# A change to a kernel

A Trainium2 kernel in raw Bass for eight cores. Each change is traced through the code before it is run; then its result is given, and at the end why.

## The inputs

From the reference program:

~~~python
kernel_name = 'mk_vit_tower_cls_d2_tok_img512_r4_559c61'
~~~

The reference program's inputs, by name, type and shape, before any split over the cores:

~~~text
x: float32 [8, 32, 32, 29]
cls_tok: float32 [1, 1, 128]
L0_tok_W: float32 [29, 128]
L0_attn_Wq: float32 [128, 512]
L0_attn_Wk: float32 [128, 512]
L0_attn_Wv: float32 [128, 1024]
L0_attn_Wo: float32 [1024, 128]
L0_attn_bo: float32 [128]
L0_attn_gamma: float32 [128]
L0_attn_beta: float32 [128]
L0_ffn_W_q: float32 [128, 1024]
L0_ffn_keys: float32 [8, 64, 2, 64]
L0_ffn_down_embed: float32 [16384, 128]
L0_ffn_up_embed: float32 [16384, 128]
L1_attn_kernel: float32 [3, 128, 128]
L1_ffn_r_w1: float32 [128, 32]
L1_ffn_r_b1: float32 [32]
L1_ffn_r_w2: float32 [32, 3]
L1_ffn_r_b2: float32 [3]
L1_ffn_wq0: float32 [128, 128]
L1_ffn_wk0: float32 [128, 128]
L1_ffn_wv0: float32 [128, 128]
L1_ffn_wo0: float32 [128, 128]
L1_ffn_wq1: float32 [128, 128]
L1_ffn_wk1: float32 [128, 64]
L1_ffn_wv1: float32 [128, 64]
L1_ffn_wo1: float32 [128, 128]
L1_ffn_wq2: float32 [128, 128]
L1_ffn_wk2: float32 [128, 16]
L1_ffn_wv2: float32 [128, 16]
L1_ffn_wo2: float32 [128, 128]
~~~

## The kernel

This version passes the check below. Parts that the changes do not touch are left out, as marked.

~~~python
import math
from contextlib import ExitStack
import numpy as np
import concourse.bass as bass
from concourse import mybir
FP32 = mybir.dt.float32
I32 = mybir.dt.int32
FR = mybir.dt.float32r
ALU = mybir.AluOpType
ACT = mybir.ActivationFunctionType
AX = mybir.AxisListType.X
CORES = 8
IMAGES = 2
SEQ = 1025
F = 29
D = 128
H0, K0 = 8, 64
NE_HEADS, NKEYS, DKEY, TOPK = 8, 64, 64, 16
H1, K1 = 8, 16
KV_OPTS = (8, 4, 1)
RH = D // 4
T = 114
NT = 9
SP = T * NT
CH = 342
NC = SP // CH
LAST = SEQ - (NT - 1) * T
BANK = 512
RUN = [TOPK // (i + 1) for i in range(TOPK)]
START = [sum(RUN[:i]) for i in range(TOPK)]
NCAND = sum(RUN)
SINGLES = next(i for i in range(TOPK) if RUN[i] == 1)
REMOVED = -3.0e38
UNITS = H0 * NT
CHUNKS = H0 * NC
STREAM = IMAGES * UNITS
ALL_CHUNKS = IMAGES * CHUNKS
RANK0 = 2048
LN_EPS = 1e-5
POST_EPS = 1e-6
MASKED = -1.0e9
PHASE = 3 * H0
PAIRS = STREAM // 6
STATS_SLOT = 1
RSTD_SLOT = STATS_SLOT + NT
NORM_SLOT = 22
TOKENS_SLOT = 33
SETUP_SLOTS = (25, 26, 28, 29, 31, 32)
OWN_KEYS = ((0, 1, 2, 3), (4, 5, 7, 8), (10, 11, 13, 14))
PEER_KEYS = 56
PEER_VALUES = 59
HIDDEN_STEP = 3
TOKENS_STEP = 1
LAST_SLOTS = 12
GELU_SLOT = 101
OWN_WEIGHTS = 126
OWN_WEIGHTS_T = (127, 128, 129)
OWN_EXPERTS = (130, 132, 133)
OWN_ADDS = (131, 133, 134)
OWN_RSTD = 135
OWN_NORM = (140, 141, 142)
OWN_TOKENS = (141, 142, 143)
STAGED = 3
GROUPS = IMAGES * NC
GROUPS_IN = 4
LOOKS_IN = 3 * GROUPS_IN
TILES = IMAGES * NT
POST_STEPS = 31
def block_of(cc):
    return cc // CHUNKS, cc % CHUNKS // H0, cc % H0
def post_slot(g):
    return PHASE * (g + 1) + 7
def look_slot(g):
    return post_slot(g) + 12
def tile_slot(lt):
    return look_slot(lt // 3) + 8 * (lt % 3)
def post_steps(slot, place):
    found = []
    for g in range(GROUPS - 1):
        k = 3 * (slot - post_slot(g)) + place
        found += [(g, k)] if 0 <= k < POST_STEPS else []
    return found
LOOK_AT = (2, 3, 4, 5, 6, 7, 9, 10, 11, 12, 14, 18)
POOL_AT = (7, 8, 13, 15)
SCALED = 12
def look_steps(slot):
    return [(lt, step) for lt in range(LOOKS_IN) for step in range(len(LOOK_AT)) if tile_slot(lt) + LOOK_AT[step] == slot]
def pool_steps(slot):
    return [(lt, step) for step in (3, 2, 0, 1) for lt in range(LOOKS_IN) if tile_slot(lt) + POOL_AT[step] == slot]
def look_exps(slot):
    return [lt for lt in range(LOOKS_IN) if slot == tile_slot(lt) + 9]
def lookahead_jobs():
    jobs = [(-1, 0, "k", 0, c) for c in range(NC)] + [(-1, 0, "q", 0, 0)] + [(-1, 0, "m", 0, c) for c in range(4)]
    for s in range(STREAM + LAST_SLOTS):
        if s % 3 == 0 and 0 <= s // 3 - 3 < ALL_CHUNKS:
            jobs.append((s, 0, "o", 0, s // 3 - 3))
        for p, slots in enumerate(OWN_KEYS):
            if s in slots[:NC]:
                jobs.append((s, 0, "k", p + 1, slots.index(s)))
            if s == slots[NC]:
                jobs.append((s, 0, "q", p + 1, 0))
        if s % 6 == 1 and 4 <= s // 6 + 1 < PAIRS:
            jobs.append((s, 0, "q", s // 6 + 1, 0))
        if s % 6 in (2, 4, 5) and 0 <= (s - PEER_KEYS) // 6 < 4:
            jobs.append((s, 0, "k", 4 + (s - PEER_KEYS) // 6, (2, 4, 5).index(s % 6)))
        if s < PHASE:
            jobs.append((s, 2, "v", s // 3, s % 3))
        if s % 3 != 1 and 0 <= s - PEER_VALUES < 3 * PHASE // 2:
            m = 2 * ((s - PEER_VALUES) // 3) + (s - PEER_VALUES) % 3
            jobs.append((s, 2, "v", H0 + m // 3, m % 3))
        if s in SETUP_SLOTS:
            jobs.append((s, 2, "w", 0, SETUP_SLOTS.index(s)))
        if 0 <= s - TOKENS_SLOT < NC:
            jobs.append((s, 2, "t", 0, s - TOKENS_SLOT))
        for g in range(GROUPS - 1):
            if s == look_slot(g) - 1:
                jobs.append((s, 2, "x", 0, g))
            if s == look_slot(g) + 1 and g < GROUPS_IN:
                jobs.append((s, 2, "d", 0, g))
        for kind, slots in (("e", OWN_WEIGHTS_T), ("u", OWN_EXPERTS), ("y", OWN_TOKENS)):
            if s in slots:
                jobs.append((s, 2, kind, 0, slots.index(s)))
        jobs += [(s, 2, "s", 0, 2 * lt + side) for lt in range(LOOKS_IN + 1) for side in range(2)
                 if s == tile_slot(lt) + 3 * side]
    return jobs
JOBS = lookahead_jobs()
FIRST_JOBS = sum(job[0] < 0 for job in JOBS)
def maxima(stage):
    p, c = stage // NC, stage % NC
    return [("max", g * NT + t, part) for g in (2 * p, 2 * p + 1) for t in range(3 * c, 3 * c + 3) for part in range(NC)]
def shift(stage, n):
    return [("shift", 2 * (stage // NC) + n, stage % NC)] if stage < STAGES2 else []
def slot_items(m):
    stages = [maxima(stage) for stage in range(STAGES2)] + [[], []]
    items = []
    if m < 0:
        for k, item in enumerate(stages[0]):
            items += [item] + ([("v", k // 6, 0)] if k % 6 == 5 else [])
        ahead = stages[1][:AHEAD]
        return items + ahead[:2] + shift(0, 0) + ahead[2:3] + shift(0, 1) + ahead[3:]
    stage, r = m // NT, m % NT
    if m < QUADS:
        own = stages[stage + 1][AHEAD + 2 * r:AHEAD + 2 * r + 2] if r < 7 else stages[stage + 2][2 * r - 14:2 * r - 12]
        items += [("score", 2 * m, 0)] + own[:1] + [("score", 2 * m + 1, 0)]
        items += (shift(stage + 1, 1) if r == 8 else []) + own[1:]
    if 1 <= m <= QUADS:
        items += [("values", m - 1, 0)]
    items += shift(stage + 1, 0) if r == 7 else []
    items += [("sum", n, 0) for n in range(STAGES2) if m == min(NT * (n + 1) + 2, QUADS + 1)]
    items += [("norm", n, 0) for n in range(STAGES2) if m == min(NT * (n + 1) + 3, QUADS + 1)]
    return items + [("out", c, 0) for c in range(NC) if m == min(NT * (NC + c + 1) + 4, QUADS + 1)]
AHEAD = 4
STAGES2 = 2 * NC
PASS1 = 4 * NT * 2
QUADS = 2 * NC * NT
PLAN = [item for m in range(-1, QUADS + 2) for item in slot_items(m)]
PAIRED = [item for item in PLAN if item[0] in ("max", "score")]
RING = [item for item in PLAN if item[0] not in ("max", "score", "values")]
BUILDS = [(kind, g, c) for g in range(4) for kind in "qk" for c in range(NC)]
BUILD_BANKS = 5
def through_ring(*item):
    return 1 + RING.index(item)
def paired_before(k, kind):
    return sum(item[0] == kind for item in PAIRED[:k])
def pair_banks(*item):
    return 2 * (PAIRED.index(item) % 3)
def jobs_at(slot, place):
    return [i for i, job in enumerate(JOBS) if job[:2] == (slot, place)]
def is_pair(job):
    return job[2] in "kq"
def pairs_before(i):
    return sum(is_pair(job) for job in JOBS[:i])
def projections_before(i):
    return sum(job[2] in "kqv" for job in JOBS[:i])
def job_of(kind, n, c):
    return next(i for i in range(len(JOBS)) if JOBS[i][2:] == (kind, n, c))
def moves_of(i):
    return 4 if JOBS[i][2] == "k" else 8
def moved_through(i):
    n = pairs_before(i)
    return 16 * sum(moves_of(k) for k in range(i + 1) if is_pair(JOBS[k]) and (n - pairs_before(k)) % STAGED == 0)
def job_bank(i):
    return i if i < FIRST_JOBS else 7
def vit_kernel(nc, x, cls_tok, W, Wq, Wk, Wv, Wo, bo, gamma, beta, W_q, keys, down, up, qkv,
               r_w1, r_b1, r_w2, r_b2, wq, wk, wv, wo, pe, out):
    ctx = ExitStack()
    with ctx:
        def sb(name, shape, dt=FP32):
            return ctx.enter_context(nc.sbuf_tensor(name, shape, dt))
        def signal(name):
            return ctx.enter_context(nc.semaphore(name))
        ps = ctx.enter_context(nc.psum_tensor("ps", [128, 8 * BANK], FP32))
        def banks(first, n, p, w):
            return ps[0:p, first * BANK:(first + n) * BANK].rearrange("p (n w) -> p n w", n=n)[:, :, 0:w]
        ident = sb("ident", [128, 128])
        sum_row = sb("sum_row", [128, 128])
        marks = sb("marks", [128, 3, 2, K1])
        mark = sb("mark", [128, 3])
        q_sign = sb("q_sign", [128, 1])
        k_sign = sb("k_sign", [128, 1])
        ones1 = sb("ones1", [1, 128])
        rank_i = sb("rank_i", [T, NT], I32)
        rank = sb("rank", [T, NT])
        base_ = sb("base", [128, NT, D])
        base = base_[0:T, :, :]
        w_tok = sb("w_tok", [F, D])
        w_k0 = sb("w_k0", [D, H0 * K0])
        w_q0 = sb("w_q0", [D, H0 * K0])
        w_vo = sb("w_vo", [D, H0, D])
        w_o0 = sb("w_o0", [D, H0, D])
        bo_t = sb("bo_t", [T, D])
        gamma_t = sb("gamma_t", [T, D])
        beta_t = sb("beta_t", [T, D])
        w_sim = sb("w_sim", [D, 2 * NE_HEADS * NKEYS])
        w_down = sb("w_down", [D, NCAND])
        w_up = sb("w_up", [NCAND, D])
        w_a1 = sb("w_a1", [D, 3, D])
        rw1 = sb("rw1", [D, RH])
        rb1 = sb("rb1", [RH, 1])
        rw2 = sb("rw2", [RH, 3])
# ... lines 221 to 232 left out
        wo_sel = sb("wo_sel", [128, 2, D])
# ... lines 234 to 262 left out
        def place(name, word, shape, dt=FP32):
            word = (word + 7) // 8 * 8
            words = (math.prod(shape[1:]) + 7) // 8 * 8
            assert word + words <= arena_words
            return nc.alloc_sbuf_tensor_at(name, shape, dt, offset=arena + 4 * word), word + words
# ... lines 268 to 286 left out
        p2 = big[0:T, o:o + 8 * CH].rearrange("p (r j q) -> p r j q", r=4, j=2)
        o = max(o + 8 * CH, 2 * SP + NT * D + 4 * SP)
        q_even, o = place("q_even", o, [T, 4, SP], FR)
        q_odd = nc.alloc_sbuf_tensor_at("q_odd", [T, 4, SP], FR, offset=nc.lookup_mloc(rings).addr)
# ... lines 291 to 309 left out
        def prob_of(n):
            return prob[:, n % 4, :, :]
# ... lines 312 to 327 left out
        STAGES = ("first", "lookup", "second", "argmin", "last")
# ... lines 329 to 401 left out
        ring_ps = signal("ring_ps")
        ring_read = signal("ring_read")
        max_ps = signal("max_ps")
        max_read = signal("max_read")
# ... lines 406 to 415 left out
        dve_seq = signal("dve_seq")
# ... lines 417 to 421 left out
        NLOAD = [0]
        NLATE = [0]
        LOOKS = 2 * LOOKS_IN
        block = ctx.enter_context(nc.Block())
        @block.sync
        def _(sp):
# ... lines 428 to 430 left out
            def load_image(b):
                xb = xs[b, :, :]
                sp.dma_start(xin[1:T, 0, :], xb[0:T - 1, :]).then_inc(x_loaded, 16)
                sp.dma_start(xin[:, 1:NT - 1, :], xb[T - 1:T * (NT - 1) - 1, :]
                             .rearrange("(t p) f -> p t f", p=T)).then_inc(x_loaded, 16)
                sp.dma_start(xin[0:LAST, NT - 1, :], xb[T * (NT - 1) - 1:SEQ - 1, :]).then_inc(x_loaded, 16)
# ... lines 437 to 440 left out
            def load(dst, src):
                NLOAD[0] += 16
                sp.dma_start(dst, src).then_inc(loaded, 16)
# ... lines 444 to 447 left out
            def load_late(dst, src):
                NLATE[0] += 16
                sp.dma_start(dst, src).then_inc(late_loaded, 16)
# ... lines 451 to 468 left out
            def move(i, dst, src, from_rows):
                n = pairs_before(i) % STAGED
                sp.dma_start(dst.bitcast(FP32), src[from_rows, n, :].bitcast(FP32)).then_inc(moved[n], 16)
            def move_keys(i, pair, c):
                if pair >= 4:
                    sp.wait_ge(score_ps, 2 * PHASE + 6 * (pair - 4) + 6)
                for j, rows in enumerate((low, high)):
                    to = (2 * pair % H0 + j, slice(CH * c, CH * (c + 1)))
                    move(i, k_all[low, to[0], to[1]], pair_high, rows)
                    move(i, k_all[high, to[0], to[1]], pair_rest, rows)
            def move_queries(i, pair):
                if pair >= 2:
                    sp.wait_ge(score_ps, 6 * (pair - 1))
                for j, rows in enumerate((low, high)):
                    for half in (low, high):
                        move(i, q_high[half, 2 * (pair % 2) + j, :], pair_high, rows)
                        move(i, q_rest[half, 2 * (pair % 2) + j, :], pair_rest, rows)
# ... lines 486 to 492 left out
            def load_routes():
                sp.wait_ge(routes_free, 1)
                for i, nkv in enumerate(KV_OPTS):
                    sp.dma_start(w_all[:, i, 0:D], wq[i]).then_inc(routes_loaded, 16)
                    for hh in range(H1):
                        kv = hh * nkv // H1
                        for first, w in ((D, wk), (2 * D, wv)):
                            sp.dma_start(w_all[:, i, first + K1 * hh:first + K1 * (hh + 1)],
                                         w[i][:, kv * K1:(kv + 1) * K1]).then_inc(routes_loaded, 16)
                        sp.dma_start(wo_all[32 * (hh % 4):32 * (hh % 4) + K1, i, hh // 4, :],
                                     wo[i][hh * K1:(hh + 1) * K1, :]).then_inc(routes_loaded, 16)
            def finish():
                for c in range(NC):
                    first, end = 3 * c, min(3 * c + 3, NT - 1)
                    sp.wait_ge(ring_read, through_ring("out", c, 0))
                    sp.dma_start(out[T * first:T * end, :].rearrange("(t p) d -> p t d", p=T),
                                 y[:, first:end, :]).then_inc(stored, 16)
                sp.dma_start(out[T * (NT - 1):SEQ, :], y[0:LAST, NT - 1, :]).then_inc(stored, 16)
# ... lines 511 to 513 left out
        ROUTE_LOADS = 16 * len(KV_OPTS) * (1 + 3 * H1)
        @block.gpsimd
        def _(pool):
# ... lines 517 to 536 left out
            def link(ins):
                done[0] += 1
                ins.then_inc(pool_seq, 1)
                pool.wait_ge(pool_seq, done[0])
# ... lines 541 to 559 left out
            def weigh(n):
                pool.wait_ge(marked, n + 1)
                pool.wait_ge(cexp_done, n + 1)
                marks_, w = left[:, n % 2, :, :], prob_of(n)
                link(nc.gpsimd.tensor_scalar(marks_, marks_, REMOVED, None, ALU.is_equal))
                nc.gpsimd.tensor_tensor(w, w, marks_, ALU.mult).then_inc(weighed, 1)
            def normalise_weights(n):
                pool.wait_ge(wsum_ready, n + 1)
                w = prob_of(n)
                over = look_over[:, n % 2, :].rearrange("p (g a) -> p g a", a=1)
                nc.gpsimd.tensor_tensor(w, w, over.broadcast_to([T, NE_HEADS, NCAND]),
                                        ALU.mult).then_inc(wnorm_ready, 1)
            def add_values(cc):
                image, c, _ = block_of(cc)
                sum_ = (xn if image else y)[:, 3 * c:3 * c + 3, :]
                pool.wait_ge(y_added, SCALED)
                pool.wait_ge(values_copied, cc - SCALED + 1)
                nc.gpsimd.tensor_tensor(sum_, sum_, value_sb, ALU.add).then_inc(values_added, 1)
            def stream():
                for s in range(STREAM + LAST_SLOTS + 8):
                    cc = s // 3 - 3
                    if s % 3 == 0 and SCALED <= cc < ALL_CHUNKS:
                        add_values(cc)
                    for lt, step in pool_steps(s):
                        if step < 2:
                            candidates(lt, (step,))
                        elif step == 2:
                            weigh(lt)
                        else:
                            normalise_weights(lt)
# ... lines 590 to 615 left out
            for k in range(2):
                pool.wait_ge(rs_part, k + 1)
                nc.gpsimd.partition_all_reduce(small[0:T, 4 + k:5 + k], small[0:T, 2 + k:3 + k], T,
                                               bass.bass_isa.ReduceOp.max).then_inc(rs_all, 1)
        @block.scalar
        def _(act):
            def copy(dst, src):
                return nc.scalar.activation(dst, src, ACT.Copy)
            def normed_T(k, dst, first):
                act.wait_ge(xnT_ps[k], 1)
                copy(dst[:].rearrange("p (c w) -> p c w", c=NC), banks(first, 3, D, CH)).then_inc(xnT_ready[k], 1)
            def summed_T(k, n):
                act.wait_ge(xnT_ps[k], 1)
                last_ = CH * (NC - 1)
                nc.scalar.activation(xnT[:, 0:last_].rearrange("p (c w) -> p c w", c=NC - 1), banks(0, NC - 1, D, CH),
                                     ACT.Copy, accum_out=token_sums[:, n, 0:1]).then_inc(xnT_ready[k], 1)
                nc.scalar.activation(xnT[:, last_:SEQ], ps[:, (NC - 1) * BANK:(NC - 1) * BANK + SEQ - last_],
                                     ACT.Copy, accum_out=token_sums[:, n, 1:2])
                copy(xnT[:, SEQ:SP], ps[:, (NC - 1) * BANK + SEQ - last_:(NC - 1) * BANK + CH]).then_inc(xnT_ready[k], 1)
            def patches(n):
                act.wait_ge(xT_ps, n)
                copy(xinT.rearrange("p (c w) -> p c w", c=NC), banks(0, 3, F, CH)).then_inc(xT_ready, 1)
            def sims_out(n):
                act.wait_ge(sim_ps, n + 1)
                if n >= 2:
                    act.wait_ge(top_ready, n - 1)
                copy(sims[:, n % 2, :], ps[0:T, 7 * BANK:8 * BANK]).then_inc(sim_sb, 1)
            def look_exp(n):
                act.wait_ge(logit_ready, n + 1)
                nc.scalar.activation(prob_of(n), prob_of(n), ACT.Exp).then_inc(cexp_done, 1)
            def look_hidden(g):
                act.wait_ge(hexp_ps, g + 1)
                tiles = hexp[:, g // NC, 3 * (g % NC):3 * (g % NC) + 3, :]
                copy(tiles.rearrange("p t c -> p (t c)"),
                     ps[0:T, 7 * BANK:7 * BANK + 3 * NCAND]).then_inc(hidden_sb, 1)
            def look_tokens(g):
                act.wait_ge(tokens_ps, NC + g + 1)
                c = g % NC
                copy(xnT_look[:, CH * c:CH * (c + 1)], ps[:, 7 * BANK:7 * BANK + CH]).then_inc(tokens_sb, 1)
            def gelu(n):
                act.wait_ge(hidden_sb, NC * (n + 1))
                nc.scalar.activation(hexp[:, n, :, :], hexp[:, n, :, :], ACT.Gelu).then_inc(gelu_done, 1)
            def weights_T(n):
                act.wait_ge(wexpT_ps, n)
                copy(wexpT.rearrange("p (c w) -> p c w", c=NC), banks(3, 3, NCAND, CH)).then_inc(wexpT_sb, 1)
            def stream():
                def values_out(cc):
                    at = 3 * cc % UNITS
                    act.wait_ge(over_sums_ready, cc - SCALED + 1)
                    act.wait_ge(oproj_done, cc + 1)
                    if cc > SCALED:
                        act.wait_ge(values_added, cc - SCALED)
                    for j in range(3):
                        last = nc.scalar.activation(value_sb[:, j, :], ps[0:T, 7 * BANK + j * D:7 * BANK + (j + 1) * D],
                                                    ACT.Copy, scale=rrec[:, at + j:at + j + 1])
                    last.then_inc(values_copied, 1)
# ... lines 672 to 764 left out
            def second_projections():
                act.wait_ge(q1_ps, 1)
                nc.scalar.activation(q1T.rearrange("p (c w) -> p c w", c=NC), banks(0, 3, D, CH),
                                     ACT.Copy, scale=0.125).then_inc(q1_act, 1)
                act.wait_ge(q1_ps, 2)
                copy(k1T.rearrange("p (c w) -> p c w", c=NC), banks(3, 3, D, CH)).then_inc(k1_ready, 1)
                act.wait_ge(q1_ps, 3)
                copy(v1.rearrange("p (c j) d -> p c (j d)", c=NC), banks(0, 3, T, 3 * D)).then_inc(q1_act, 1)
# ... lines 773 to 815 left out
            def result_chunk(gc):
                g, c = gc // NC, gc % NC
                act.wait_ge(pv3_quad, (gc + 1) * NT)
                copy(o2T[:, g, CH * c:CH * (c + 1)], ps[:, 6 * BANK:6 * BANK + CH]).then_inc(o3_sb, 1)
            def routed_attention():
                for m in range(QUADS + 1):
                    if m < QUADS:
                        kk = LAST if m % NT == NT - 1 else T
                        for n in (2 * m, 2 * m + 1):
                            act.wait_ge(s3_ps, n + 1)
                            if n >= 4:
                                act.wait_ge(pv3_quad, n // 2 - 1)
                            nc.scalar.activation(p2[0:kk, n % 4, :, :], banks(pair_banks("score", n, 0), 2, kk, CH),
                                                 ACT.Exp).then_inc(p3_ready, 1)
                    if m > 0 and m % NT == 0:
                        result_chunk(m // NT - 1)
            def load(dst, src):
                NLOAD[0] += 16
                act.dma_start(dst, src).then_inc(loaded, 16)
# ... lines 835 to 852 left out
        def _(dve):
# ... lines 854 to 862 left out
            def link(ins):
                done[0] += 1
                ins.then_inc(dve_seq, 1)
                dve.wait_ge(dve_seq, done[0])
            def stats_of(src):
                for t in range(NT):
                    last = nc.vector.bn_stats(stats[:, t, :], src[:, t, :])
                link(last)
            RSTD_STEPS = 12
            def counted(ins):
                done[0] += 1
                ins.then_inc(dve_seq, 1)
                return done[0]
# ... lines 876 to 891 left out
            def rstd(eps):
                for step in range(RSTD_STEPS):
                    link(rstd_step(step, eps))
            def rstd_of(src, eps):
                stats_of(src)
                rstd(eps)
            def normalise(dst, src, first=0, end=NT):
                for t in range(first, end):
                    last = nc.vector.tensor_scalar(dst[:, t, :], src[:, t, :], mv[:, t, 0:1],
                                                   rst[:, 0, t:t + 1], ALU.subtract, ALU.mult)
                return last
            def over_tiles(v):
                return v[:].rearrange("p (a n) -> p a n", a=1).broadcast_to([T, NT, D])
            def wide(v):
                return v[:].rearrange("p (c j) d -> p c (j d)", c=NC)
            def row_max(first, dst):
                return nc.vector.tensor_reduce(dst, ps[0:T, first:first + SEQ], axis=AX, op=ALU.max, negate=True)
            def beside_stream(s):
                if 0 <= s - STATS_SLOT < NT:
# ... lines 911 to 970 left out
                def of(v):
                    return v[:, first:end, :]
                def thrice(v):
                    return v[:].rearrange("p (a n) -> p a n", a=1).broadcast_to([T, 3, D])
# ... lines 975 to 1003 left out
            def stream():
                dve.wait_ge(loaded, NLOAD[0])
                nc.vector.tensor_tensor(y[:], xn[:], over_tiles(bo_t), ALU.add)
                def rest(i):
                    n = pairs_before(i) % STAGED
                    dve.wait_ge(high_done, projections_before(i) + 1)
                    nc.vector.tensor_tensor(pair_rest[:, n, :], ps[:, job_bank(i) * BANK:job_bank(i) * BANK + CH],
                                            pair_high[:, n, :].bitcast(FP32), ALU.subtract).then_inc(rest_done, 1)
# ... lines 1012 to 1014 left out
                for s in range(STREAM + LAST_SLOTS):
# ... lines 1016 to 1043 left out
                    if s < STREAM:
# ... lines 1045 to 1049 left out
                        nc.vector.tensor_tensor_reduce(
                            out=mring[:, s % 3, 0:SEQ], in0=ring[:, s % 2, 0:SEQ], in1=mring[:, s % 3, 0:SEQ],
                            scale=-1.0 / math.sqrt(K0), scalar=3.0e38, op0=ALU.add, op1=ALU.min,
                            accum_out=rowmax[:, s % UNITS:s % UNITS + 1]).then_inc(masked, 1)
                    for g, k in post_steps(s, 2):
                        post_step(g, k)
                    own_step(s, 2)
            def best_of_side(n, half):
                src = sims[:, n % 2, :].rearrange("p (g k) -> p g k", k=NKEYS)
                tt = top[:, n // 2 % 2, n % 2, :, :]
                if half == 0:
                    dve.wait_ge(sim_sb, n + 1)
                    for g in range(NE_HEADS):
                        last = nc.vector.max(tt[:, g, 0:8], src[:, g, :])
                    link(last)
                elif half == 1:
# ... lines 1066 to 1068 left out
                else:
                    for g in range(NE_HEADS):
                        last = nc.vector.max(tt[:, g, 8:16], src[:, g, :])
                    last.then_inc(top_ready, 1)
            def best_of_tile(t):
                after = [0, 0]
                for half in range(3):
                    for side in range(2):
# ... lines 1077 to 1083 left out
                        for g in range(NE_HEADS):
                            if half == 1:
                                last = nc.vector.match_replace(src[:, g, :], tt[:, g, 0:8], src[:, g, :], REMOVED)
                            else:
                                places = slice(4 * half, 4 * half + 8)
                                last = nc.vector.max(tt[:, g, places], src[:, g, :])
                        if half == 2:
                            last.then_inc(top_ready, 1)
# ... lines 1092 to 1095 left out
            def mark_best(n, step):
# ... lines 1097 to 1101 left out
                for g in range(NE_HEADS):
                    if step % 2 == 0:
                        last = nc.vector.max(best[:, n % 2, g, places], src[:, g, :])
                    else:
                        last = nc.vector.match_replace(left[:, n % 2, g, :], best[:, n % 2, g, places],
# ... lines 1107 to 1111 left out
            def weight_sums(n):
                dve.wait_ge(weighed, n + 1)
                link(nc.vector.reduce_sum(look_sum[:, n % 2, :], prob_of(n), axis=AX))
                nc.vector.reciprocal(look_over[:, n % 2, :], look_sum[:, n % 2, :]).then_inc(wsum_ready, 1)
            def over_heads(n):
                dve.wait_ge(wnorm_ready, n + 1)
                nc.vector.reduce_sum(wexp[:, n // NT, n % NT, :], prob_of(n).rearrange("p h c -> p c h"),
                                     axis=AX).then_inc(heads_added, 1)
            def look_step(n, step):
                if step < 6:
                    best_of_side(2 * n + step // 3, step % 3)
                elif step < 10:
                    mark_best(n, step - 6)
                elif step == 10:
                    weight_sums(n)
                else:
                    over_heads(n)
            def expert_weights(n):
                dve.wait_ge(gelu_done, n)
                dve.wait_ge(heads_added, n * NT)
                nc.vector.tensor_tensor(wexp[:, n - 1, :, :], wexp[:, n - 1, :, :], hexp[:, n - 1, :, :],
                                        ALU.mult).then_inc(wexp_ready, 1)
            def attend_max(s):
                dve.wait_ge(s1_ps, s + 1)
                row_max(0, rowmax[:, s:s + 1]).then_inc(s1_max, 1)
            def last_post_steps():
                best_of_tile(LOOKS_IN)
                for k in range(POST_STEPS):
                    post_step(GROUPS - 1, k)
                    if k == 8:
                        attend_max(0)
                    if 14 <= k < 30 and k % 4 == 2:
                        mark_best(LOOKS_IN, k // 4 - 3)
# ... lines 1145 to 1164 left out
            def both_cases():
                dve.wait_ge(p1T_ps, NT)
                dve.wait_ge(o1_read, NT)
                whole = both[:]
                link(nc.vector.tensor_tensor(whole, h[:], y[:], ALU.add))
                rstd_of(whole, LN_EPS)
                nc.vector.tensor_copy(mv_y[:], mv[:])
                link(nc.vector.tensor_copy(rst_y[:], rst[:, 0:1, :]))
            def select_case(keep):
                mean, rs = mv[:, :, 0], rst[:, 0, :]
                drop = small[0:T, 30:30 + NT]
                link(nc.vector.tensor_scalar(drop, keep, -1.0, 1.0, ALU.mult, ALU.add))
                nc.vector.tensor_tensor(mv_h[:, :, 0], mv_h[:, :, 0], drop, ALU.mult)
                nc.vector.tensor_tensor(rst_h[:, 0, :], rst_h[:, 0, :], drop, ALU.mult)
                nc.vector.tensor_tensor(mean, mv_y[:, :, 0], keep, ALU.mult)
                link(nc.vector.tensor_tensor(rs, rst_y[:, 0, :], keep, ALU.mult))
                nc.vector.tensor_tensor(mean, mean, mv_h[:, :, 0], ALU.add)
                link(nc.vector.tensor_tensor(rs, rs, rst_h[:, 0, :], ALU.add))
# ... lines 1183 to 1194 left out
                link(nc.vector.tensor_scalar(rs[0:LAST, NT - 1:NT], ps[0:LAST, 7 * BANK + NT - 1:7 * BANK + NT],
                                             -1.0, None, ALU.mult))
                nc.vector.reduce_max(small[0:T, 2:3], rs, axis=AX).then_inc(rs_part, 1)
                dve.wait_ge(rs_all, 1)
                link(nc.vector.scalar_tensor_tensor(eq, rs, small[0:T, 4:5], rank[:], ALU.is_equal, ALU.mult))
                nc.vector.reduce_max(small[0:T, 3:4], eq, axis=AX).then_inc(rs_part, 1)
                dve.wait_ge(rs_all, 2)
                link(nc.vector.tensor_scalar(keep, rank[:], small[0:T, 5:6], None, ALU.not_equal))
                select_case(keep)
                for t in range(NT):
                    last = nc.vector.scalar_tensor_tensor(h[:, t, :], y[:, t, :], keep[:, t:t + 1], h[:, t, :],
                                                          ALU.mult, ALU.add)
                link(last)
            def routed_setup():
                dve.wait_ge(xnT_ready[4], 2)
                nc.vector.tensor_scalar(small[:, 9:10], token_sums[:, 1, 0:1], token_sums[:, 1, 1:2], 1.0 / SEQ,
                                        ALU.add, ALU.mult).then_inc(mean_ready, 1)
                dve.wait_ge(r1_ps, 1)
                nc.vector.tensor_scalar(small[0:RH, 10:11], ps[0:RH, 6 * BANK:6 * BANK + 1], rb1[:], 0.0,
                                        ALU.add, ALU.max).then_inc(r1_ready, 1)
                dve.wait_ge(r2_ps, 1)
                lg, ex, oh = small[0:1, 13:16], small[0:1, 16:19], small[0:1, 50:53]
                link(nc.vector.tensor_tensor(lg, ps[0:1, 7 * BANK:7 * BANK + 3], rb2[:], ALU.add))
                link(nc.vector.reduce_max(small[0:1, 12:13], lg, axis=AX))
                nc.vector.tensor_scalar(lg, lg, small[0:1, 12:13], None, ALU.subtract).then_inc(route_in, 1)
                dve.wait_ge(route_exp, 1)
                link(nc.vector.reciprocal(small[0:1, 11:12], small[0:1, 19:20]))
                link(nc.vector.tensor_scalar(lg, ex, small[0:1, 11:12], None, ALU.mult))
                link(nc.vector.reduce_max(small[0:1, 12:13], lg, axis=AX))
                link(nc.vector.tensor_scalar(oh, lg, small[0:1, 12:13], None, ALU.is_equal))
                link(nc.vector.tensor_tensor(small[0:1, 54:55], oh[:, 0:1], oh[:, 1:2], ALU.mult))
                link(nc.vector.tensor_tensor(oh[:, 1:2], oh[:, 1:2], small[0:1, 54:55], ALU.subtract))
                link(nc.vector.tensor_tensor(small[0:1, 55:56], oh[:, 0:1], oh[:, 1:2], ALU.add))
                nc.vector.tensor_scalar(oh[:, 2:3], small[0:1, 55:56], -1.0, 1.0, ALU.mult,
                                        ALU.add).then_inc(onehot, 1)
                dve.wait_ge(onehot_ps, 1)
                link(nc.vector.tensor_copy(small[:, 57:60], ps[:, 6 * BANK:6 * BANK + 3]))
                def choose(dst, parts):
                    link(nc.vector.tensor_scalar(dst, parts[0], small[:, 57:58], None, ALU.mult))
                    for i in (1, 2):
                        link(nc.vector.scalar_tensor_tensor(dst, parts[i], small[:, 57 + i:58 + i], dst,
                                                            ALU.mult, ALU.add))
                dve.wait_ge(routes_loaded, ROUTE_LOADS)
                dve.wait_ge(thrice_zero, 1)
                choose(w_sel, [w_all[:, i, :] for i in range(3)])
                for n, scale in enumerate((1.0 / math.sqrt(K1), 1.0)):
                    src = w_sel[:, D * n:D * (n + 1)].rearrange("p (h a c) -> p h a c", h=H1, a=1)
                    last = nc.vector.tensor_scalar(w_thrice[:, n, :, 0:3, :], src.broadcast_to([D, H1, 3, K1]),
                                                   scale, None, ALU.mult)
                last.then_inc(wsel_ready, 1)
                for i, (kind, g, c) in enumerate(BUILDS):
                    dve.wait_ge(build_high, i + 1)
                    part = slice(CH * c, CH * (c + 1))
                    sign = q_sign if kind == "q" else k_sign
                    for dst, rows in zip(q_head, head_rows) if kind == "q" else [(k4, slice(0, T))]:
                        last = nc.vector.scalar_tensor_tensor(
                            dst[rows, g, part], qk_high[rows, "qk".index(kind), part].bitcast(FP32), sign[rows, :],
                            ps[rows, i % BUILD_BANKS * BANK:i % BUILD_BANKS * BANK + CH], ALU.mult, ALU.add)
                    last.then_inc(build_read, 1)
                for item in PLAN:
                    if item[0] == "max":
                        pair_max(*item[1:])
                    elif item in RING:
                        ring_step(*item)
                    if item == ("shift", 3, 0):
                        choose(wo_sel[:].rearrange("p g n -> p (g n)"),
                               [wo_all[:, i, :, :].rearrange("p g n -> p (g n)") for i in range(3)])
            over_sums = stage[0:T, 0:3 * 128]
            third_max = stage[0:T, SP + CH:SP + CH + NC * PASS1].rearrange("p (n c) -> p n c", c=NC)
            def stage_max(stage):
                p, c = stage // NC, stage % NC
                tiles = slice(6 * c, 6 * c + 6)
                def of(v):
                    return v[:].rearrange("p (g n) -> p g n", g=4)[:, 2 * p:2 * p + 2, tiles]
                thirds = third_max.rearrange("p (g n) c -> p g n c", g=4)[:, 2 * p:2 * p + 2, tiles, :]
                link(nc.vector.tensor_reduce(of(rowmax), thirds, axis=AX, op=ALU.min))
                link(nc.vector.tensor_copy(of(max_high), of(rowmax)))
                heads = mpad[:, 2 * p:2 * p + 2, 3 * c:3 * c + 3, :].rearrange("p g t (j m) -> p g (t j) m", j=2)
                nc.vector.tensor_copy(heads[:, :, :, 3 * K1], of(max_high).bitcast(FP32))
                nc.vector.tensor_tensor(heads[:, :, :, 3 * K1 + 1], of(rowmax), of(max_high).bitcast(FP32),
                                        ALU.subtract).then_inc(m_ready, 1)
            def pair_max(u, part):
                k = paired_before(PAIRED.index(("max", u, part)), "max")
                width = min(CH, SEQ - CH * part)
                dve.wait_ge(max_ps, k + 1)
                nc.vector.tensor_reduce(third_max[:, 2 * u:2 * u + 2, part],
                                        banks(pair_banks("max", u, part), 2, T, width), axis=AX, op=ALU.max,
                                        negate=True).then_inc(max_read, 1)
                g, t = u // NT, u % NT
                if (g % 2, t % 3, part) == (1, 2, NC - 1):
                    dve.wait_ge(max_read, k + 1)
                    stage_max(g // 2 * NC + t // 3)
            def ring_step(kind, n, c):
                r = RING.index((kind, n, c))
                dve.wait_ge(ring_ps, r + 1)
                bank = ps[:, 7 * BANK:8 * BANK]
                if kind == "v":
                    dve.wait_ge(pads_zero, 1)
                    nc.vector.tensor_copy(v2[:, 3 * n:3 * n + 3, :, 0:K1],
                                          bank[0:T, 0:3 * D].rearrange("p (t h c) -> p t h c", t=3, h=H1)
                                          ).then_inc(ring_read, 1)
                elif kind == "shift":
                    part = slice(CH * c, CH * (c + 1))
                    for q, rows in zip(q_head, head_rows):
                        last = nc.vector.tensor_tensor(q[rows, n, part], bank[rows, 0:CH],
                                                       q[rows, n, part].bitcast(FP32), ALU.add)
                    last.then_inc(ring_read, 1)
                elif kind == "sum":
                    over = small[0:T, 20:20 + 3 * 4]
                    nc.vector.reciprocal(over, bank[0:T, 0:3 * 4]).then_inc(ring_read, 1)
                    dve.wait_ge(ring_read, r + 1)
                    nc.vector.tensor_copy(over_sums.rearrange("p (n c) -> p n c", c=32),
                                          over.rearrange("p (n a) -> p n a", a=1).broadcast_to([T, 12, 32])
                                          ).then_inc(over_ready, 1)
                elif kind == "norm":
                    part = (slice(None), n // NC, slice(CH * (n % NC), CH * (n % NC + 1)))
                    nc.vector.tensor_tensor(o2T[part], o2T[part], bank[:, 0:CH], ALU.mult).then_inc(ring_read, 1)
                else:
                    tiles = (slice(None), slice(3 * n, 3 * n + 3), slice(None))
                    nc.vector.tensor_tensor(y[tiles].rearrange("p t d -> p (t d)"), bank[0:T, 0:3 * D],
                                            h[tiles].rearrange("p t d -> p (t d)"), ALU.add).then_inc(ring_read, 1)
            def first_tokens(dst, n):
                dve.wait_ge(tok_ready, n)
                nc.vector.tensor_tensor(wide(dst), banks(0, 3, T, 3 * D), wide(base), ALU.add).then_inc(tok_read, 1)
                dve.wait_ge(tok_read, n)
            dve.wait_ge(cls_loaded, 32)
            first_tokens(h, 1)
            rstd_of(h, LN_EPS)
            normalise(xn, h).then_inc(xn_ready[0], 1)
# ... lines 1324 to 1341 left out
        def _(pe_):
            def mm(out_, lhsT, rhs, start=True, stop=True):
                return nc.tensor.matmul(out_, lhsT, rhs, start=start, stop=stop)
# ... lines 1345 to 1368 left out
            def three_chunks(first, lhsT, rhs):
                for c in range(NC):
                    last = mm(ps[0:lhsT.shape[1], (first + c) * BANK:(first + c) * BANK + CH], lhsT,
                              rhs[:, CH * c:CH * (c + 1)])
                return last
            def tokens_T(src, width, first=0):
                for t in range(NT):
                    at = (first + t // 3) * BANK + (t % 3) * T
                    last = nc.tensor.transpose(ps[0:width, at:at + T], src[:, t, :], ident[0:T, 0:T])
                return last
            def by_token(first, xT_, rhs):
                for t in range(NT):
                    at = (first + t // 3) * BANK + (t % 3) * D
                    last = mm(ps[0:T, at:at + D], xT_[:, T * t:T * (t + 1)], rhs)
                return last
            def normed_T(k, first):
                pe_.wait_ge(xn_ready[k], 1)
                tokens_T(xn, D, first).then_inc(xnT_ps[k], 1)
                pe_.wait_ge(xnT_ready[k], 1 if k == 0 else 2)
            def patches(n):
                pe_.wait_ge(x_loaded, 48)
                pe_.sem_clear(x_loaded)
                tokens_T(xin, F).then_inc(xT_ps, 1)
                pe_.wait_ge(xT_ready, n)
                pe_.wait_ge(tok_w_loaded, 16)
                by_token(0, xinT, w_tok[:]).then_inc(tok_ready, 1)
            def similarities(n):
                t, side = n // 2 % NT, n % 2
                mm(ps[0:T, 7 * BANK:8 * BANK], xnT_look[:, T * t:T * (t + 1)],
                   w_sim[:, side * BANK:(side + 1) * BANK]).then_inc(sim_ps, 1)
            def expert_output(n):
                pe_.wait_ge(wexp_ready, n + 1)
                tokens_T(wexp[:, n, :, :], NCAND, 3).then_inc(wexpT_ps, 1)
                pe_.wait_ge(wexpT_sb, n)
                by_token(3, wexpT, w_up[:]).then_inc(eout_ps, 1)
            def fuse_weights(i, c):
                if c == 2:
                    pe_.wait_ge(fuse_sb, 2)
                first = job_bank(i) * BANK
                for n in range(4):
                    hh = 4 * (c % 2) + n
                    dst = ps[:, first + n * D:first + (n + 1) * D]
                    if c < 2:
                        last = nc.tensor.transpose(dst, w_vo[:, hh, :], ident[:])
                    else:
                        last = mm(dst, w_vT[:, hh, :], w_o0[:, hh, :])
                last.then_inc(fuse_ps, 1)
# ... lines 1416 to 1514 left out
                def wait_moved(i):
                    pe_.wait_ge(moved[pairs_before(i) % STAGED], moved_through(i))
# ... lines 1517 to 1567 left out
            def values(m):
# ... lines 1569 to 1571 left out
                if m == 0:
                    pe_.wait_ge(ring_read, through_ring("v", NC - 1, 0))
                if kt == 0 and gc >= 1:
                    pe_.wait_ge(o3_sb, gc)
# ... lines 1576 to 1580 left out
            def look_hidden(g):
                for j in range(3):
                    t = 3 * (g % NC) + j
                    at = 7 * BANK + j * NCAND
                    last = mm(ps[0:T, at:at + NCAND], xnT_look[:, T * t:T * (t + 1)], w_down[:])
                last.then_inc(hexp_ps, 1)
            def look_tokens(g):
                pe_.wait_ge(look_ready, g + 1)
                for j in range(3):
                    last = nc.tensor.transpose(ps[:, 7 * BANK + T * j:7 * BANK + T * (j + 1)],
                                               (y, xn)[g // NC][:, 3 * (g % NC) + j, :], ident[0:T, 0:T])
                last.then_inc(tokens_ps, 1)
            def more_similarities(n):
                pe_.wait_ge(sim_sb, n)
                similarities(n)
            def second_projections():
                pe_.wait_ge(xnT_ready[2], NC)
                three_chunks(0, w_a1[:, 0, :], xnT).then_inc(q1_ps, 1)
                three_chunks(3, w_a1[:, 1, :], xnT).then_inc(q1_ps, 1)
                pe_.wait_ge(q1_act, 1)
                by_token(0, xnT, w_a1[:, 2, :]).then_inc(q1_ps, 1)
                pe_.wait_ge(q1_act, 2)
# ... lines 1603 to 1663 left out
            def routed_setup():
                normed_T(4, 0)
                pe_.wait_ge(mean_ready, 1)
                mm(ps[0:RH, 6 * BANK:6 * BANK + 1], rw1[:], small[:, 9:10]).then_inc(r1_ps, 1)
                pe_.wait_ge(r1_ready, 1)
                mm(ps[0:1, 7 * BANK:7 * BANK + 3], small[0:RH, 10:11], rw2[:]).then_inc(r2_ps, 1)
                pe_.wait_ge(onehot, 1)
                mm(ps[:, 6 * BANK:6 * BANK + 3], ones1[:], small[0:1, 50:53]).then_inc(onehot_ps, 1)
                pe_.wait_ge(wsel_ready, 1)
                for i, (kind, g, c) in enumerate(BUILDS):
                    if i >= BUILD_BANKS:
                        pe_.wait_ge(build_read, i - BUILD_BANKS + 1)
                    w = w_thrice[:, "qk".index(kind), 2 * g:2 * g + 2, :, :].rearrange("p h r c -> p (h r c)")
                    mm(ps[:, i % BUILD_BANKS * BANK:i % BUILD_BANKS * BANK + CH], w,
                       xnT[:, CH * c:CH * (c + 1)]).then_inc(build_ps, 1)
                pe_.wait_ge(build_read, len(BUILDS))
                pe_.wait_ge(pads_zero, 1)
            def pair_free(k):
                if k >= 3 and PAIRED[k - 3][0] == "max":
                    pe_.wait_ge(max_read, paired_before(k - 2, "max"))
                elif k >= 3:
                    pe_.wait_ge(p3_ready, paired_before(k - 2, "score"))
            def pair_max(u, part):
                pair_free(PAIRED.index(("max", u, part)))
                g, t, first = u // NT, u % NT, pair_banks("max", u, part)
                for j in range(2):
                    at = (first + j) * BANK
                    last = mm(ps[0:T, at:at + CH], q_head[j][:, g, T * t:T * (t + 1)], k4[0:T, g, CH * part:CH * (part + 1)])
                last.then_inc(max_ps, 1)
            def pair_scores(n):
                gc, kt = n // 2 // NT, n // 2 % NT
                g, c, first = 2 * (gc // NC) + n % 2, gc % NC, pair_banks("score", n, 0)
                kk = LAST if kt == NT - 1 else T
                pair_free(PAIRED.index(("score", n, 0)))
                pe_.wait_ge(ring_read, through_ring("shift", g, c))
                for j in range(2):
                    at = (first + j) * BANK
                    last = mm(ps[0:kk, at:at + CH], k4[0:T, g, T * kt:T * kt + kk], q_head[j][:, g, CH * c:CH * (c + 1)])
                last.then_inc(s3_ps, 1)
            def ring_item(kind, n, c):
                r = RING.index((kind, n, c))
                if r >= 1:
                    pe_.wait_ge(ring_read, r)
                bank = ps[:, 7 * BANK:8 * BANK]
                if kind == "v":
                    for i in range(3):
                        t = 3 * n + i
                        last = mm(bank[0:T, D * i:D * (i + 1)], xnT[:, T * t:T * (t + 1)], w_sel[:, 2 * D:3 * D])
                elif kind == "shift":
                    pe_.wait_ge(m_ready, n // 2 * NC + c + 1)
                    for i in range(3):
                        last = nc.tensor.transpose(bank[:, T * i:T * (i + 1)], mpad[:, n, 3 * c + i, :], ident[0:T, 0:T])
                elif kind == "sum":
                    pe_.wait_ge(o3_sb, n + 1)
                    heads = sum_row[:].rearrange("p (j c) -> p j c", c=32)[:, :, 0]
                    for i in range(3):
                        t = 3 * (n % NC) + i
                        last = mm(bank[0:T, 4 * i:4 * i + 4], o2T[:, n // NC, T * t:T * (t + 1)], heads)
                elif kind == "norm":
                    pe_.wait_ge(over_ready, n + 1)
                    for i in range(3):
                        last = nc.tensor.transpose(bank[:, T * i:T * (i + 1)], stage[0:T, 128 * i:128 * (i + 1)],
                                                   ident[0:T, 0:T])
                else:
                    pe_.wait_ge(ring_read, through_ring("norm", NC + n, 0))
                    for i in range(3):
                        t = 3 * n + i
                        for g in range(2):
                            last = mm(bank[0:T, D * i:D * (i + 1)], o2T[:, g, T * t:T * (t + 1)], wo_sel[:, g, :],
                                      start=(g == 0), stop=(g == 1))
                last.then_inc(ring_ps, 1)
            def routed_attention():
                for item in PLAN:
                    if item[0] == "max":
                        pair_max(*item[1:])
                    elif item[0] == "score":
                        pair_scores(item[1])
                    elif item[0] == "values":
                        values(item[1])
                    else:
                        ring_item(*item)
            pe_.wait_ge(pool_setup, 2)
            patches(1)
            pe_.wait_ge(tok_read, 1)
            patches(2)
            normed_T(0, 3)
            pe_.wait_ge(tok_read, 2)
            pe_.wait_ge(loaded, NLOAD[0])
            stream()
            second_projections()
            look_and_attend()
            expert_output(1)
            row_sums()
            routed_setup()
            routed_attention()
_INS = ['x', 'cls_tok', 'L0_tok_W', 'L0_attn_Wq', 'L0_attn_Wk', 'L0_attn_Wv', 'L0_attn_Wo', 'L0_attn_bo',
        'L0_attn_gamma', 'L0_attn_beta', 'L0_ffn_W_q', 'L0_ffn_keys', 'L0_ffn_down_embed', 'L0_ffn_up_embed',
        'L1_attn_kernel', 'L1_ffn_r_w1', 'L1_ffn_r_b1', 'L1_ffn_r_w2', 'L1_ffn_r_b2', 'L1_ffn_wq0', 'L1_ffn_wk0',
        'L1_ffn_wv0', 'L1_ffn_wo0', 'L1_ffn_wq1', 'L1_ffn_wk1', 'L1_ffn_wv1', 'L1_ffn_wo1', 'L1_ffn_wq2',
        'L1_ffn_wk2', 'L1_ffn_wv2', 'L1_ffn_wo2']
def position_table():
    position = np.arange(2 * (SEQ - 1), dtype=np.float32)[:, None]
    div_term = np.exp(np.arange(0, D, 2, dtype=np.float32) * (-math.log(10000.0) / D))
    pe = np.zeros((2 * (SEQ - 1), D), dtype=np.float32)
    pe[:, 0::2] = np.sin(position * div_term)
    pe[:, 1::2] = np.cos(position * div_term)
    table = np.zeros((SP, D), np.float32)
    table[1:SEQ] = pe[:SEQ - 1]
    return table
def kernel(**inputs):
    import concourse.bacc as bacc
    from concourse.bass_utils import run_bass_kernel_spmd
    nc = bacc.Bacc("TRN2", target_bir_lowering=False, num_devices=CORES, dynamic_dma_scratch_size=1024)
    arrays, aps = {}, {}
    for name in _INS + ['position_table']:
        a = position_table() if name == 'position_table' else np.ascontiguousarray(inputs[name])
        arrays[f"in_{name}"] = a
        shape = (IMAGES,) + a.shape[1:] if name == 'x' else a.shape
        aps[name] = nc.dram_tensor(f"in_{name}", shape, mybir.dt.from_np(a.dtype), kind="ExternalInput").ap()
    out = nc.dram_tensor("out", (SEQ, D), FP32, kind="ExternalOutput").ap()
    a = [aps[n] for n in _INS]
    last = a[19:]
    vit_kernel(nc, *a[:19], [last[0], last[4], last[8]], [last[1], last[5], last[9]],
               [last[2], last[6], last[10]], [last[3], last[7], last[11]], aps['position_table'], out)
    x = arrays["in_x"]
    cores = [{**arrays, "in_x": np.ascontiguousarray(x[[c, 0]])} for c in range(CORES)]
    r = run_bass_kernel_spmd(nc, cores, core_ids=list(range(CORES)))
    return np.stack([r.results[c]["out"] for c in range(CORES)])
~~~

## The check

Each version is built for the chip and then run in the instruction-level simulator with its race detector on. The run must end, and the outputs must be finite and agree with the reference within bounds. A version can fail by a data race, a semaphore race, a deadlock, NaN or inf, wrong values, a read of memory that it has not written, or a refusal by the build. The simulator fills memory that was never written with NaN and refuses most reads of bytes that still belong to an earlier tile. The race detector takes semaphore waits and drains, with what follows from them, as order. Queue order serves between TensorE's matmuls and transposes, except in the row-tile case below; on another engine it does not order a compute instruction's write after an earlier compute instruction's read, whatever the distance. It also counts as data races, when nothing orders them, two engines on one PSUM bank and 32-partition quadrant, reads included; two matmuls from different row tiles of one tiling mode into one bank and quadrant; and two Pool instructions in which different Q7 cores both read or both write the same 16 partitions, the cores being counted from each operand's start partition. A wait on an engine's compute instruction covers its earlier compute instructions. Most reads of SBUF or PSUM bytes last written under another tensor's name are refused, padding included.

## Change 1, to the kernel above

~~~diff
--- before.py
+++ after.py
@@ -148,11 +148,12 @@
     items += shift(stage + 1, 0) if r == 7 else []
     items += [("sum", n, 0) for n in range(STAGES2) if m == min(NT * (n + 1) + 2, QUADS + 1)]
     items += [("norm", n, 0) for n in range(STAGES2) if m == min(NT * (n + 1) + 3, QUADS + 1)]
-    return items + [("out", c, 0) for c in range(NC) if m == min(NT * (NC + c + 1) + 4, QUADS + 1)]
+    return items + [("out", c, 0) for c in range(NC) if m == OUT_SLOTS[c]]
 AHEAD = 4
 STAGES2 = 2 * NC
 PASS1 = 4 * NT * 2
 QUADS = 2 * NC * NT
+OUT_SLOTS = (QUADS - 4, QUADS - 2, QUADS + 1)
 PLAN = [item for m in range(-1, QUADS + 2) for item in slot_items(m)]
 PAIRED = [item for item in PLAN if item[0] in ("max", "score")]
 RING = [item for item in PLAN if item[0] not in ("max", "score", "values")]
@@ -1256,7 +1257,7 @@
                         pair_max(*item[1:])
                     elif item in RING:
                         ring_step(*item)
-                    if item == ("shift", 3, 0):
+                    if item == ("shift", 3, NC - 1):
                         choose(wo_sel[:].rearrange("p g n -> p (g n)"),
                                [wo_all[:, i, :, :].rearrange("p g n -> p (g n)") for i in range(3)])
             over_sums = stage[0:T, 0:3 * 128]
@@ -1725,7 +1726,7 @@
                         last = nc.tensor.transpose(bank[:, T * i:T * (i + 1)], stage[0:T, 128 * i:128 * (i + 1)],
                                                    ident[0:T, 0:T])
                 else:
-                    pe_.wait_ge(ring_read, through_ring("norm", NC + n, 0))
+                    pe_.wait_ge(ring_read, through_ring("norm", NC + max(n, 1), 0))
                     for i in range(3):
                         t = 3 * n + i
                         for g in range(2):
~~~

### Trace

1. The diff, in order.
   - `slot_items`: the slot of each `("out", c, 0)` now comes from `OUT_SLOTS[c]`. This alters the order of `PLAN` and `RING`, so the indices behind `ring_ps` and `ring_read` (PSUM bank 7, `y`, `h`, `o2T`).
   - New constant `OUT_SLOTS = (QUADS - 4, QUADS - 2, QUADS + 1)`.
   - DVE: the `choose` that fills `wo_sel` from `wo_all` and `small[:, 57:60]` moves from after `("shift", 3, 0)` to after `("shift", 3, NC - 1)`.
   - PE: the out item waits for `through_ring("norm", NC + max(n, 1), 0)`.

2. Names. `QUADS = 2*3*9 = 54`, so `OUT_SLOTS = (50, 52, 55)`. It is assigned before `PLAN` is built, and `slot_items` is first called there. `range(-1, QUADS + 2)` runs m to 55. Each slot is met once, so `RING` keeps its count, with one entry per out item. For m = -1 the function returns early. No name is missing.

3. Slots of the tail.
   - The old out slots were min(40,55)=40, 49 and min(58,55)=55.
   - Sums stand at 11, 20, 29, 38, 47, 55.
   - Norms stand at 12, 21, 30, 39, 48, 55.
   - The new tail is sum 4 (47), norm 4 (48), out 0 (50), out 1 (52), then in slot 55 sum 5, norm 5, out 2.

4. Does `("shift", 3, 2)` exist, and is it before the first out? `shift(5, 1)` gives `("shift", 2*(5//3)+1, 2)` = `("shift", 3, 2)`. It is called as `shift(stage + 1, 1) if r == 8`, so stage 4, m = 44. The old trigger was `shift(3, 1)` at m = 26. `choose` now runs once, after the m = 44 shift and before norm 4's DVE step at 48.

5. Could PE read `wo_sel` before `choose` is done? Out 0 at slot 50 waits for norm 4, whose `ring_read` increment comes from the DVE `tensor_tensor` at slot 48. Every instruction in `choose` is a `link`, with `dve.wait_ge(dve_seq, done[0])` behind it, so all three writes are complete before the DVE goes on. The old wait on norm 3 (slot 39) would precede the m = 44 trigger, but `max(0, 1)` lifts it to norm 4. The general `pe_.wait_ge(ring_read, r)` demands at least as much. Outs 1 and 2 wait for norms 4 and 5. The read is covered.

6. Are the `o2T` data right? Out n reads chunk n of both groups, which needs norms n and 3+n. Out 0 needs 0 and 3, out 1 needs 1 and 4, out 2 needs 2 and 5; all precede in `RING`. `result_chunk` writes each (g, c) once, and gc = 5 is another chunk from those outs 0 and 1 read. Values agree with the old order.

7. Can the new order deadlock? PE and DVE walk the same `PLAN`. Out 0's norm 4 index is below its own r, so the wait points backwards. Norm 4 needs `over_ready` 5 from sum 4, which needs `o3_sb` 5; ACT does `result_chunk(4)` at m = 45, after values 44 in slot 45. Sum 5 in slot 55 needs `result_chunk(5)` at m = 54, which needs 54 values; values 53 stand in slot 54. `choose` waits only on its own semaphore. Score items do not wait on an out. No cycle appears.

8. Reuse around the moved items. Bank 7: a PE ring item waits for all r earlier `ring_read`s, so DVE's read is over before PE writes. `over` and `over_sums` for sum 5: DVE has waited for norm 4's `ring_ps`, and PE issued norm 4 only after `over_ready`, so the old copy and transposes are finished. Out items write neither buffer. Out reads `h` and writes disjoint `y` tiles.

9. `finish` on SP waits `through_ring("out", c, 0)`, recomputed from the new `RING`, increasing in c. The printed ring steps are the incrementers of `ring_read`, all on DVE. The three stores are held back until their tiles are written.

10. Do `choose`'s sources survive from m = 26 to m = 44? `small[:, 57:60]` is apart from `small[0:T, 20:32]`. `wo_sel` is its own `sb`. In that span ACT first writes `o2T[:, 1, ...]` (m = 36), and DVE fills `third_max` for groups 2 and 3. The allocation of `wo_all` is on lines left out, so an overlap with these cannot be seen; no printed line writes it after `load_routes`.

11. Weighing. The riskiest new access is PE's first read of `wo_sel` in out 0, closed by the wait for norm 4 together with the linked `choose`. The one residue is the unseen place of `wo_all`. The printed lines give no failure, so the forecast is a pass.

Verdict before the run: it passes the check (chance of passing: 89 in 100).

### Result

The version passed the check. It also gave the right result on a Trainium2 chip.

## Why change 1 passed

A near version failed with a data race:

~~~text
RaceCondition: Single-core race (core 0)
READ(wo_sel) without proper synchronization with prior op WRITE(wo_sel) which is DVE instruction #2805, but this READ is only synchronized with DVE instructions through #2802.
[cut]
~~~

From that version to this one:

~~~diff
--- before.py
+++ after.py
@@ -154,5 +154,5 @@
 PASS1 = 4 * NT * 2
 QUADS = 2 * NC * NT
-OUT_SLOTS = (QUADS - 8, QUADS - 4, QUADS + 1)
+OUT_SLOTS = (QUADS - 4, QUADS - 2, QUADS + 1)
 PLAN = [item for m in range(-1, QUADS + 2) for item in slot_items(m)]
 PAIRED = [item for item in PLAN if item[0] in ("max", "score")]
@@ -1727,5 +1727,5 @@
                                                    ident[0:T, 0:T])
                 else:
-                    pe_.wait_ge(ring_read, through_ring("norm", NC + n, 0))
+                    pe_.wait_ge(ring_read, through_ring("norm", NC + max(n, 1), 0))
                     for i in range(3):
                         t = 3 * n + i
~~~

The riskiest access is the first PE read of `wo_sel`, in `("out", 0, 0)`. DVE now fills `wo_sel` only after `("shift", 3, NC - 1)`, in slot 44. The three writes of `choose` come after that shift's `ring_read` increment, so a wait that reaches only the shift does not cover them.

Here out 0 stands in slot 50, and norm 4, in slot 48, is the ring item directly before it. Its DVE step comes after `choose`, whose instructions are each a `link`. The rule, from the code and the check, is that a wait on an engine's compute instruction covers its earlier compute instructions. Both `pe_.wait_ge(ring_read, r)` and the wait on `through_ring("norm", NC + max(n, 1), 0)` reach the same count.

In the near version out 0 stood in slot 46. The ring item before it was the slot 44 shift, and `NC + n` named norm 3, from slot 39. The message shows a read synchronized through #2802 against a write at #2805. That fits a shift ending at #2802 and the three writes of `choose` after it (likely).

The move to `QUADS - 4` already closes the race, and the `max` wait repeats the general one. With the `max` but slot 46 kept, PE would wait for a norm later in its own queue (not run).

The trace in hindsight. The forecast was right. Step 5 decided it: norm 4's `ring_read` follows the linked `choose`. It credits the `max` first, though the general wait on `r` gives the same count once out 0 is in slot 50. One count is off: step 9 speaks of three stores, but `finish` issues four; the last, for tile `NT - 1`, stands behind the same wait for out 2, so the conclusion holds. Step 10 rested on left-out lines for where `wo_all` lies. The simulator pass and, separately, the right result on the chip leave no sign of an overlap there.

To carry over. When a one-time write is moved later in a shared plan, find the last semaphore increment before it and check that the first reader waits for one issued after it; a generic wait on the previous ring item may stop short of the write.
